# A change to a kernel

A Trainium2 kernel in Tile for eight cores. Each change is traced through the code before it is run; then its result is given, and at the end why.

## The inputs

From the reference program:

~~~python
kernel_name = 'mk_hybrid_d1_jaxref_r8_379b2b'
~~~

The reference program's inputs, by name, type and shape, before any split over the cores:

~~~text
L0_attn_a_x: bfloat16 [4, 512, 128]
L0_attn_a_Wq: bfloat16 [128, 128]
L0_attn_a_Wk: bfloat16 [128, 128]
L0_attn_a_Wv: bfloat16 [128, 128]
L0_attn_a_Wo: bfloat16 [128, 128]
L0_attn_a_bo: bfloat16 [128]
L0_attn_b_A: bfloat16 [256, 16]
L0_attn_b_Bm: bfloat16 [256, 16]
L0_attn_b_Cm: bfloat16 [16, 256]
L0_attn_b_Dv: bfloat16 [256]
L0_attn_b_W_dt: bfloat16 [256, 1]
L0_attn_b_conv_w: bfloat16 [256, 1, 3]
L0_attn_b_W_in: bfloat16 [512, 128]
L0_attn_b_W_out: bfloat16 [128, 256]
L0_ffn_Wg: bfloat16 [8, 128]
L0_ffn_bg: bfloat16 [8]
L0_ffn_bias: bfloat16 [8]
L0_ffn_W1: bfloat16 [8, 512, 128]
L0_ffn_b1: bfloat16 [8, 512]
L0_ffn_W2: bfloat16 [8, 128, 512]
L0_ffn_b2: bfloat16 [8, 128]
L0_ffn_Ws1: bfloat16 [512, 128]
L0_ffn_bs1: bfloat16 [512]
L0_ffn_Ws2: bfloat16 [128, 512]
L0_ffn_bs2: bfloat16 [128]
~~~

## The kernel

This version passes the check below.

~~~python
import ml_dtypes
import numpy as np
from concourse import bass, mybir
from concourse.kernels.custom_comms.operand import DstId, remote_transfer
from concourse.libnrt import (
    PhysicalAddress,
    get_dma_mask_from_physical,
    logical_to_physical_core_id,
)
BF = mybir.dt.bfloat16
F32 = mybir.dt.float32
AF = mybir.ActivationFunctionType
OP = mybir.AluOpType
AX = mybir.AxisListType
EPS = 1e-5
THR = 1.0
K_ID, K_NEG, K_HM, K_DM, K_N = 0, 128, 256, 272, 288
C_I0, C_I1, C_COS1, C_SIN1, C_N1 = 0, 128, 256, 768, 1280
D_COS2, D_SIN2, D_SOB, D_SPA, D_SOA, D_SPB, D_SIG, D_N2 = 0, 384, 768, 770, 772, 774, 776, 784
SLOTS = ((3, 1), (0, 1), (2, 0), (3, 2), (1, 0))
def input_shard_spec():
    return {"L0_attn_a_x": (("core_a", "core_b"), None, None)}
def build_consts():
    k = np.zeros((128, K_N), np.float32)
    k[:, K_ID : K_ID + 128] = np.eye(128)
    k[:, K_NEG : K_NEG + 128] = np.tril(np.full((128, 128), -80000.0), -1)
    for h in range(16):
        k[h * 8 : h * 8 + 8, K_HM + h] = 1
        for o in (0, 8):
            k[(64 if h < 8 else 0) + h % 8 + o, K_DM + h] = 1
    c1 = np.zeros((2, 128, C_N1), np.float32)
    c2 = np.zeros((2, 128, D_N2), np.float32)
    inv = 1.0 / 10000.0 ** (np.arange(0, 8, 2, dtype=np.float32) / 8)
    for s in range(2):
        c1[s, :, C_I0 : C_I0 + 128] = np.eye(128) * (1 - s)
        c1[s, :, C_I1 : C_I1 + 128] = np.eye(128) * s
        def table(fn, slots):
            pos = np.concatenate([SLOTS[i][s] * 128 + np.arange(128, dtype=np.float32) for i in slots])
            return fn(pos[None, :] * inv[(np.arange(128) % 8) // 2][:, None])
        c1[s, :, C_COS1 : C_COS1 + 512] = table(np.cos, (0, 1, 1, 2))
        c1[s, :, C_SIN1 : C_SIN1 + 512] = table(np.sin, (0, 1, 1, 2))
        c2[s, :, D_COS2 : D_COS2 + 384] = table(np.cos, (3, 3, 4))
        c2[s, :, D_SIN2 : D_SIN2 + 384] = table(np.sin, (3, 3, 4))
        if s == 0:
            c2[s, 0, D_SPA + 1] = 1
            c2[s, 1, D_SPB + 0] = 1
        else:
            c2[s, 1, D_SPA + 0] = 1
            c2[s, 0, D_SPB + 1] = 1
            c2[s, 0, D_SOB + 1] = 1
            c2[s, 127, D_SOA + 0] = 1
        c2[s, :, D_SIG] = s
        c2[s, :, D_SIG + 1] = 1 - s
    cv = lambda a: a.astype(ml_dtypes.bfloat16)
    return cv(k), cv(c1.reshape(256, C_N1)), cv(c2.reshape(256, D_N2))
def send_arms(tc):
    for arm in tc.SwitchCoreId([mybir.EngineType.Pool], n=512):
        rank = arm.logical % 8
        base = arm.logical - rank
        def to(r, base=base, arm=arm):
            dst = logical_to_physical_core_id(base + r, arm.node_id_4, trn_type="TRN2")
            pa = PhysicalAddress.from_phys(dst)
            src = logical_to_physical_core_id(arm.logical, arm.node_id_4, trn_type="TRN2")
            mask = get_dma_mask_from_physical(src, dst)
            return DstId(rid=pa.rid, pnc=pa.pnc), [1 << b for b in range(16) if mask >> b & 1]
        yield rank, to
def kernel(tc, ins, outs):
    nc = tc.nc
    x = ins["L0_attn_a_x"]
    out = outs[0]
    P = lambda n: ins["L0_attn_a_" + n]
    S = lambda n: ins["L0_attn_b_" + n]
    Fi = lambda n: ins["L0_ffn_" + n]
    k0, k1, k2 = build_consts()
    kc0 = nc.inline_tensor(k0, "kc0")
    kc1 = nc.inline_tensor(k1, "kc1")
    kc2 = nc.inline_tensor(k2, "kc2")
    ydr = nc.dram_tensor("ydr", [4, 512, 128], BF)
    V, A, G, T, SP = nc.vector, nc.scalar, nc.gpsimd, nc.tensor, nc.sync
    with (
        tc.manual_schedule(),
        tc.sbuf_pool(name="w", bufs=1) as wp,
        tc.sbuf_pool(name="t", bufs=2) as tp,
        tc.sbuf_pool(name="h", bufs=5) as hp,
        tc.sbuf_pool(name="p", bufs=4) as pp_,
        tc.psum_pool(name="big", bufs=2) as pbig,
        tc.psum_pool(name="sa", bufs=2) as psa,
        tc.psum_pool(name="sb", bufs=2) as psb,
    ):
        cnt = [0]
        def big():
            cnt[0] += 1
            return pbig.tile([128, 1024], F32, name=f"big{cnt[0]}", tag="big")
        def sm(j, dt=F32):
            cnt[0] += 1
            return (psa, psb)[j].tile([128, 512 if dt == F32 else 1024], dt, name=f"s{cnt[0]}", tag=f"s{j}")
        def W(shape, dt, name):
            return wp.tile(shape, dt, name=name)
        def mm(o, l, r, st=True, sp=True):
            return T.matmul(o, lhsT=l, rhs=r, start=st, stop=sp, skip_group_check=True)
        xb = W([128, 4, 128], BF, "xb")
        kc = W([128, K_N], BF, "kc")
        c1 = W([128, C_N1], BF, "c1")
        c2 = W([128, D_N2], BF, "c2")
        wT = W([128, 4, 128], BF, "wT")
        W1T = W([128, 9, 512], BF, "W1T")
        W2T = W([128, 4, 9, 128], BF, "W2T")
        WinT = W([128, 512], BF, "WinT")
        w0 = W([128, 9, 512], BF, "w0")
        WoutT = W([128, 2, 128], BF, "WoutT")
        CmT = W([128, 2, 16], BF, "CmT")
        SP.dma_start(out=xb[:], in_=x[0].rearrange("(b p) d -> p b d", p=128))
        for i, n in enumerate(("Wq", "Wk", "Wv")):
            SP.dma_start_transpose(out=wT[:, i : i + 1, :], in_=P(n)[:, :])
        SP.dma_start_transpose(out=W1T[:, 8:9, :], in_=Fi("Ws1")[:, :])
        SP.dma_start_transpose(
            out=W1T[:, 0:8, :].rearrange("p e h -> p (e h)").unsqueeze(1),
            in_=Fi("W1")[:, :, :].rearrange("e h d -> (e h) d"),
        )
        SP.dma_start_transpose(out=wT[:, 3:4, :], in_=P("Wo")[:, :])
        SP.dma_start_transpose(out=W2T[:, :, 8, :], in_=Fi("Ws2")[:, :])
        for a in range(3):
            SP.dma_start(
                out=w0[:, 3 * a : 3 * a + 3, :].rearrange("p e h -> p (e h)"),
                in_=W1T[0:1, 3 * a : 3 * a + 3, :].rearrange("p e h -> p (e h)").unsqueeze(1).to_broadcast([1, 128, 1536]),
            )
        SP.dma_start_transpose(out=WinT[:].unsqueeze(1), in_=S("W_in")[:, :])
        SP.dma_start_transpose(out=WoutT[:], in_=S("W_out")[:, :])
        SP.dma_start_transpose(out=CmT[:], in_=S("Cm")[:, :])
        SP.dma_start_transpose(
            out=W2T[:, :, 0:8, :].rearrange("p a e d -> p a (e d)"),
            in_=Fi("W2")[:, :, :].rearrange("e d h -> (e d) h"),
        )
        s_ = A.partition_id() & 1
        A.dma_start(out=c1[:], in_=kc1[bass.ds(s_ * 128, 128), :])
        A.preload_act_table(AF.Exp)
        A.dma_start(out=c2[:], in_=kc2[bass.ds(s_ * 128, 128), :])
        G.dma_start(out=kc[:], in_=kc0[:, :])
        boB = W([128, 128], BF, "boB")
        G.dma_start(out=boB[:], in_=P("bo")[:].partition_broadcast(128))
        Wgn = W([8, 128], BF, "Wgn")
        G.dma_start(out=Wgn[:], in_=Fi("Wg")[:, :])
        gb = W([8, 2], BF, "gb")
        G.dma_start(out=gb[:, 0:1], in_=Fi("bg")[:].unsqueeze(1))
        G.dma_start(out=gb[:, 1:2], in_=Fi("bias")[:].unsqueeze(1))
        mhalf = W([128, 4], F32, "mhalf")
        V.memset(mhalf[:], -0.5)
        wz = W([128, 512], BF, "wz")
        V.memset(wz[:], 0.0)
        warm = sm(1)
        def keep_warm(n, to=None):
            for _ in range(n):
                mm((to or warm)[:, 0:512], wz[:, 0:128], wz[:])
        keep_warm(9)
        b2z = W([128, 128], BF, "b2z")
        V.memset(b2z[:], 0.0)
        CmZ = W([128, 2, 256], BF, "CmZ")
        V.memset(CmZ[:], 0.0)
        Va = W([128, 5, 16, 9], BF, "Va")
        V.memset(Va[:, 0:3, :, 8:9], 1.0)
        QA = W([128, 16, 256], BF, "QA")
        QB = W([128, 16, 128], BF, "QB")
        KL = W([128, 256], BF, "KL")
        KH = W([128, 2, 256], BF, "KH")
        V.memset(QA[64:128, 0:8, :], 0.0)
        V.memset(QB[64:128, 0:8, :], 0.0)
        G.memset(KL[64:128, :], 0.0)
        G.memset(KH[0:64, 1, :], 0.0)
        A.copy(out=QA[0:64, 8:16, :], in_=wz[0:64, 0:256].unsqueeze(1).to_broadcast([64, 8, 256]))
        gram = sm(1)
        for i in range(2):
            mm(gram[:, i * 128 : (i + 1) * 128], wT[:, i, :], wT[:, i, :])
        gsq = W([128, 256], BF, "gsq")
        A.activation(out=gsq[:], in_=gram[:, 0:256], func=AF.Square)
        A.copy(out=QB[0:64, 8:16, :], in_=wz[0:64, 0:128].unsqueeze(1).to_broadcast([64, 8, 128]))
        def stats(src, nb, tag):
            st = tp.tile([128, nb, 6], F32, name=f"st{tag}", tag=f"st{nb}")
            mv = tp.tile([128, nb, 2], F32, name=f"mv{tag}", tag=f"mv{nb}")
            rs = tp.tile([128, nb], F32, name=f"rs{tag}", tag=f"rs{nb}")
            for j in range(nb):
                V.bn_stats(out=st[:, j, :], in_=src[:, j, :])
            for j in range(nb):
                V.bn_aggr(out=mv[:, j, :], in_=st[:, j, :])
            V.tensor_scalar(out=rs[:], in0=mv[:, :, 1], scalar1=EPS, scalar2=None, op0=OP.add)
            G.tensor_tensor(out=rs[:], in0=rs[:], in1=mhalf[:, 0:nb], op=OP.pow)
            return mv, rs
        def normed(dst, src, mv, rs, j):
            return V.tensor_scalar(
                out=dst, in0=src, scalar1=mv[:, j, 0:1], scalar2=rs[:, j : j + 1], op0=OP.subtract, op1=OP.mult
            )
        ident = kc[:, K_ID : K_ID + 128]
        lo = stats(xb[:, 0:2, :], 2, "a0")
        hi = stats(xb[:, 2:4, :], 2, "a1")
        HM = W([128, 16, 128], BF, "HM")
        G.tensor_copy(out=HM[:], in_=kc[:, K_HM : K_HM + 16].unsqueeze(2).to_broadcast([128, 16, 128]))
        AB = W([128, 2, 2, 16], BF, "AB")
        G.dma_start(out=AB[:, 0], in_=S("A")[:, :].rearrange("(a p) n -> p a n", p=128))
        G.dma_start(out=AB[:, 1], in_=S("Bm")[:, :].rearrange("(a p) n -> p a n", p=128))
        Wdt = W([128, 2, 2], BF, "Wdt")
        G.dma_start(out=Wdt[:, 0, :], in_=S("W_dt")[:, :].rearrange("(a p) o -> p (a o)", p=128))
        G.dma_start(out=Wdt[:, 1, :], in_=S("Dv")[:].rearrange("(a p) -> p a", p=128))
        cwB = W([128, 256, 3], BF, "cwB")
        G.dma_start(
            out=cwB[:].rearrange("p e k -> p (e k)"),
            in_=S("conv_w")[:, :, :].rearrange("e o k -> (e o k)").partition_broadcast(128),
        )
        DvB = W([128, 256], BF, "DvB")
        G.dma_start(out=DvB[:], in_=S("Dv")[:].partition_broadcast(128))
        Winn = W([128, 2, 128], BF, "Winn")
        G.dma_start(out=Winn[:], in_=S("W_in")[256:512, :].rearrange("(a p) d -> p a d", p=128))
        xh = W([128, 4, 128], BF, "xh")
        def norm_in(*blocks):
            for b in blocks:
                normed(xh[:, b, :], xb[:, b, :], *(lo, hi)[b // 2], b % 2)
        norm_in(0, 1)
        wR = W([128, 2, 64, 2], BF, "wR")
        wv = wT[:, 0:2, :].rearrange("p w (i two) -> p w i two", two=2)
        V.tensor_scalar(out=wR[:, :, :, 0], in0=wv[:, :, :, 1], scalar1=-1.0, scalar2=None, op0=OP.mult)
        V.tensor_copy(out=wR[:, :, :, 1], in_=wv[:, :, :, 0])
        norm_in(3, 2)
        wq, wk = wT[:, 0, :], wT[:, 1, :]
        wqr, wkr = (wR[:, i].rearrange("p i t -> p (i t)") for i in range(2))
        sg = W([128, 2], F32, "sg")
        V.tensor_copy(out=sg[:], in_=c2[:, D_SIG : D_SIG + 2])
        for i in range(2):
            V.tensor_copy(out=Va[:, 3 + i, :, 8:9], in_=sg[:, i : i + 1].unsqueeze(1).to_broadcast([128, 16, 1]))
        Fq = sm(1)
        for i in range(2):
            mm(Fq[:, i * 16 : (i + 1) * 16], gsq[:, i * 128 : (i + 1) * 128], kc[:, K_HM : K_HM + 16], i == 0, True)
        ones = W([128, 1], BF, "ones")
        V.memset(ones[:], 1.0)
        Fm = W([128, 2, 16], BF, "Fm")
        Fs = W([1, 32], F32, "Fs")
        ok = W([1, 16], F32, "ok")
        safe = W([1, 1], mybir.dt.int32, "safe")
        xs1 = big()
        xs2 = sm(0)
        for i in (1, 0, 2, 3, 4):
            o = xs1[:, i * 128 : (i + 1) * 128] if i < 3 else xs2[:, (i - 3) * 128 : (i - 2) * 128]
            b0, b1 = SLOTS[i]
            mm(o, xh[:, b0, :], c1[:, C_I0 : C_I0 + 128], True, False)
            mm(o, xh[:, b1, :], c1[:, C_I1 : C_I1 + 128], False, True)
        V.tensor_tensor(
            out=Fm[:], in0=Fq[:, 0:32].rearrange("p (i h) -> p i h", i=2),
            in1=kc[:, K_HM : K_HM + 16].unsqueeze(1).to_broadcast([128, 2, 16]), op=OP.mult,
        )
        Ft = sm(1)
        mm(Ft[0:1, 0:32], ones[:], Fm[:].rearrange("p i h -> p (i h)"))
        xT1 = W([128, 384], BF, "xT1")
        xT2 = W([128, 256], BF, "xT2")
        A.copy(out=xT1[:], in_=xs1[:, 0:384])
        V.tensor_copy(out=xT2[:], in_=xs2[:, 0:256])
        V.tensor_copy(out=Fs[:], in_=Ft[0:1, 0:32])
        V.scalar_tensor_tensor(
            out=ok[:], in0=Fs[:, 0:16], scalar=(16.0 / 70.0) ** 4, in1=Fs[:, 16:32], op0=OP.mult, op1=OP.mult
        )
        V.tensor_scalar(out=ok[:], in0=ok[:], scalar1=THR, scalar2=None, op0=OP.is_le)
        V.tensor_reduce(out=safe[:], in_=ok[:], axis=AX.X, op=OP.min)
        qk1 = W([128, 512], BF, "qk1")
        q2 = W([128, 128], BF, "q2")
        pr1, pm1, pq2 = sm(1), big(), big()
        for pp, a, b in ((pr1, wqr, wkr), (pm1, wq, wk)):
            mm(pp[:, 0:256], a, xT1[:, 0:256])
            mm(pp[:, 256:512], b, xT1[:, 128:384])
        for o, a, b in ((0, wqr, wkr), (512, wq, wk)):
            mm(pq2[:, o : o + 128], a, xT2[:, 0:128])
            mm(pq2[:, o + 128 : o + 384], b, xT2[:, 0:256])
        vp = sm(0)
        for i, xv in enumerate((xT1[:, 128:256], xT1[:, 256:384], xT2[:, 0:128], xT2[:, 128:256])):
            mm(vp[:, i * 128 : (i + 1) * 128], xv, wT[:, 2, :])
        vh = lambda i: vp[:, i * 128 : (i + 1) * 128].rearrange("p (h d) -> p h d", h=16)
        r1 = [W([128, 512], BF, f"r1{i}") for i in range(3)]
        r2 = [W([128, 384], BF, f"r2{i}") for i in range(4)]
        A.copy(out=r1[0][:], in_=pr1[:])
        V.tensor_tensor(out=r1[1][:], in0=pm1[:, 0:512], in1=c1[:, C_COS1 : C_COS1 + 512], op=OP.mult)
        safe_r = nc.values_load(
            safe[0:1, 0:1], engines=[mybir.EngineType.PE, mybir.EngineType.DVE],
            skip_runtime_bounds_check_because="only compared with zero",
        )
        V.tensor_tensor(out=r1[2][:], in0=r1[0][:], in1=c1[:, C_SIN1 : C_SIN1 + 512], op=OP.mult)
        V.tensor_tensor(out=qk1[:], in0=r1[1][:], in1=r1[2][:], op=OP.add)
        A.copy(out=r2[0][:], in_=pq2[:, 0:384])
        A.copy(out=r2[1][:], in_=pq2[:, 512:896])
        G.tensor_copy(out=KH[:, 0, :], in_=qk1[:, 256:512])
        def rope2():
            V.tensor_tensor(out=r2[2][:], in0=r2[0][:], in1=c2[:, D_SIN2 : D_SIN2 + 384], op=OP.mult)
            V.tensor_tensor(out=r2[3][:], in0=r2[1][:], in1=c2[:, D_COS2 : D_COS2 + 384], op=OP.mult)
            V.tensor_tensor(out=q2[:], in0=r2[2][:, 0:128], in1=r2[3][:, 0:128], op=OP.add)
            V.tensor_tensor(out=KL[0:64, :], in0=r2[2][0:64, 128:384], in1=r2[3][0:64, 128:384], op=OP.add)
            V.tensor_tensor(out=KH[64:128, 1, :], in0=r2[2][64:128, 128:384], in1=r2[3][64:128, 128:384], op=OP.add)
        def half(h0):
            return slice(0, 64) if h0 < 8 else slice(64, 128)
        def maskA(h0, n):
            r = half(h0)
            V.tensor_tensor(
                out=QA[r, h0 : h0 + n, :].rearrange("p h (b c) -> p h b c", b=2),
                in0=qk1[r, 0:256].rearrange("p (b c) -> p b c", b=2).unsqueeze(1).to_broadcast([64, n, 2, 128]),
                in1=HM[r, h0 : h0 + n, :].unsqueeze(2).to_broadcast([64, n, 2, 128]),
                op=OP.mult,
            )
        def maskB(h0, n):
            r = half(h0)
            V.tensor_tensor(
                out=QB[r, h0 : h0 + n, :], in0=q2[r, :].unsqueeze(1).to_broadcast([64, n, 128]),
                in1=HM[r, h0 : h0 + n, :], op=OP.mult,
            )
        keys = [
            [c[:, i * 128 : (i + 1) * 128] for c in cs for i in range(2)]
            for cs in ((qk1[:, 256:512], KL[:]), (KH[:, 0, :], KH[:, 1, :]))
        ]
        K_A, K_O2, K_B, K_O1 = range(4)
        neg = kc[:, K_NEG : K_NEG + 128]
        def softexp(sp, name):
            pT = pp_.tile([128, 8, 128], BF, name=name, tag="pT")
            A.activation(out=pT[:].rearrange("p u c -> p (u c)"), in_=sp[:], func=AF.Exp, scale=0.125)
            return pT
        def scoresA(g):
            sp = big()
            for i in range(4):
                h = 4 * g + i
                kk = keys[h // 8]
                mm(sp[:, i * 256 : i * 256 + 128], kk[K_A], QA[:, h, 128:256], True, False)
                mm(sp[:, i * 256 : i * 256 + 128], ident, neg, False, True)
                mm(sp[:, i * 256 + 128 : i * 256 + 256], kk[K_O2], QA[:, h, 0:128])
            return sp
        def valuesA(g, pT):
            for i in range(4):
                h = 4 * g + i
                mm(oA[:, :, h, :], pT[:, 2 * i + 1, :], Va[:, 3:5, h, :], g == 0 and i == 0, False)
                mm(oA[:, 0, h, :], pT[:, 2 * i, :], Va[:, 0, h, :], False, True)
        keysB = (K_A, K_B, K_O1)
        def scoresB(g):
            sp = big()
            for i in range(8):
                h, k = divmod(8 * g + i, 3)
                mm(sp[:, i * 128 : (i + 1) * 128], keys[h // 8][keysB[k]], QB[:, h, :], True, k != 1)
                if k == 1:
                    mm(sp[:, i * 128 : (i + 1) * 128], ident, neg, False, True)
            return sp
        def valuesB(g, pT):
            for i in range(8):
                h, k = divmod(8 * g + i, 3)
                mm(oB[:, h, :], pT[:, i, :], Va[:, k, h, :], g == 0 and i == 0, k == 2)
        x1 = W([128, 2, 128], F32, "x1")
        obs = W([128, 16, 9], F32, "obs")
        WgT = W([128, 8], BF, "WgT")
        Wg2 = W([8, 128], BF, "Wg2")
        gc = W([8, 1], F32, "gc")
        def gate_weights():
            V.tensor_copy(out=gc[:], in_=Wgn[:, 0:1])
            V.tensor_scalar(out=Wg2[:], in0=Wgn[:], scalar1=gc[:], scalar2=None, op0=OP.subtract)
            V.tensor_tensor(out=Wg2[:, 0:1], in0=gb[:, 0:1], in1=gb[:, 1:2], op=OP.add)
            pt = sm(0, BF)
            T.transpose(out=pt[:, 0:8], in_=Wg2[:], identity=ident[0:8, 0:8])
            V.tensor_copy(out=WgT[:], in_=pt[:, 0:8])
        A.copy(out=Va[:, 0, :, 0:8], in_=vh(0))
        for i in range(2):
            A.activation(out=Va[:, 3 + i, :, 0:8], in_=vh(1), func=AF.Copy, scale=sg[:, i : i + 1])
        A.copy(out=Va[:, 1:3, :, 0:8], in_=vp[:, 256:512].rearrange("p (b h d) -> p b h d", b=2, h=16))
        def true_max():
            MA = W([128, 256], BF, "MA")
            MB = W([128, 512], BF, "MB")
            for h in range(0, 16, 4):
                maskA(h, 4)
            rope2()
            maskB(0, 8)
            maskB(8, 8)
            pt = sm(1, BF)
            T.transpose(out=pt[:, 0:128], in_=neg, identity=ident)
            V.memset(MB[:], 0.0)
            V.tensor_copy(out=MA[:, 0:128], in_=pt[:, 0:128])
            V.tensor_copy(out=MB[:, 256:384], in_=pt[:, 0:128])
            for o, c in ((MA, 1), (MB, 0)):
                V.tensor_scalar(
                    out=o[:, 128:256], in0=sg[:, c : c + 1].to_broadcast([128, 128]), scalar1=-80000.0, scalar2=None,
                    op0=OP.mult,
                )
            bt = big()
            mx = W([128, 3, 16], F32, "mx")
            for g in range(4):
                for i in range(4):
                    o = bt[:, i * 256 : (i + 1) * 256]
                    mm(o, QA[:, 4 * g + i, 128:256], qk1[:, 256:512], True, False)
                    mm(o, ident, MA[:], False, True)
                V.tensor_reduce(
                    out=mx[:, 0, 4 * g : 4 * g + 4], in_=bt[:].rearrange("p (i c) -> p i c", i=4), axis=AX.X, op=OP.max
                )
            for g in range(8):
                for i in range(2):
                    o = bt[:, i * 512 : (i + 1) * 512]
                    q = QB[:, 2 * g + i, :]
                    mm(o[:, 0:256], q, qk1[:, 256:512], True, False)
                    mm(o[:, 256:512], q, KL[:] if g < 4 else KH[:, 1, :], False, False)
                    mm(o, ident, MB[:], False, True)
                V.tensor_reduce(
                    out=mx[:, 1, 2 * g : 2 * g + 2], in_=bt[:].rearrange("p (i c) -> p i c", i=2), axis=AX.X, op=OP.max
                )
            V.tensor_scalar(out=mx[:, 2, :], in0=mx[:, 0, :], scalar1=sg[:, 0:1], scalar2=None, op0=OP.mult)
            V.scalar_tensor_tensor(
                out=mx[:, 2, :], in0=mx[:, 1, :], scalar=sg[:, 1:2], in1=mx[:, 2, :], op0=OP.mult, op1=OP.add
            )
            MT = W([128, 3, 128], BF, "MT")
            V.memset(MT[:], 0.0)
            for c, h in ((64, 0), (0, 8)):
                V.tensor_scalar(out=MT[:, :, c : c + 8], in0=mx[:, :, h : h + 8], scalar1=-1.0, scalar2=None, op0=OP.mult)
                V.scalar_tensor_tensor(
                    out=MT[:, :, c + 8 : c + 16], in0=mx[:, :, h : h + 8], scalar=-1.0, in1=MT[:, :, c : c + 8],
                    op0=OP.mult, op1=OP.subtract,
                )
            pt = sm(1, BF)
            for i in range(3):
                T.transpose(out=pt[:, i * 128 : (i + 1) * 128], in_=MT[:, i, :], identity=ident)
            for r, h in ((slice(64, 80), slice(0, 8)), (slice(0, 16), slice(8, 16))):
                for i, o in enumerate((QA[:, :, 128:256], QB[:, :, :], QA[:, :, 0:128])):
                    V.tensor_tensor(
                        out=o[r, h, :], in0=pt[r, i * 128 : (i + 1) * 128].unsqueeze(1).to_broadcast([16, 8, 128]),
                        in1=kc[r, K_DM + h.start : K_DM + h.stop].unsqueeze(2).to_broadcast([16, 8, 128]), op=OP.mult,
                    )
            V.memset(qk1[64:80, 256:512], 1.0)
            V.memset(KL[64:80, :], 1.0)
            V.memset(KH[0:16, :, :], 1.0)
        with tc.If(safe_r == 0):
            true_max()
        maskA(0, 2)
        maskA(2, 2)
        sp_next = scoresA(0)
        maskA(4, 4)
        maskA(8, 4)
        maskA(12, 4)
        rope2()
        maskB(0, 8)
        maskB(8, 8)
        ovA = sm(0)
        oA = ovA[:, 0:288].rearrange("p (b h d) -> p b h d", b=2, h=16)
        ovB = sm(1)
        oB = ovB[:, 0:144].rearrange("p (h d) -> p h d", h=16)
        W1p = W([128, 9, 512], BF, "W1p")
        units = [(e, t) for e in range(9) for t in range(4)]
        groups = [units[i : i + 8] for i in range(0, 36, 8)]
        xt = [[W([128, 128], BF, f"xt{f}{j}") for j in range(2)] for f in range(2)]
        wr = [[W([128, 128], BF, f"wr{f}{j}") for j in range(2)] for f in range(2)]
        def frames():
            for f in range(2):
                for j in range(2):
                    G.memset(xt[f][j][:, 0:1], 1.0)
                    G.memset(wr[f][j][:], 0.0)
                    G.memset(wr[f][j][:, 8:9], 1.0)
        def post_attn(j):
            rec = tp.tile([128, 16, 1], F32, name=f"rec{j}", tag="rec")
            at = tp.tile([128, 128], BF, name=f"at{j}", tag="at")
            if j == 0:
                o = oA[:, 0]
            else:
                tot = W([128, 16, 9], F32, "tot")
                V.tensor_tensor(out=tot[:], in0=oB, in1=obs[:], op=OP.add)
                o = tot[:]
            V.reciprocal(out=rec[:], in_=o[:, :, 8:9])
            V.tensor_tensor(
                out=at[:].rearrange("p (h d) -> p h d", h=16), in0=o[:, :, 0:8], in1=rec[:].to_broadcast([128, 16, 8]),
                op=OP.mult,
            )
            if j == 0:
                V.tensor_copy(out=obs[:], in_=oA[:, 1])
            yield
            pt = sm(j, BF)
            T.transpose(out=pt[:, 0:128], in_=at[:], identity=ident)
            atT = tp.tile([128, 128], BF, name=f"atT{j}", tag="atT")
            V.tensor_copy(out=atT[:], in_=pt[:, 0:128])
            yield
            po = sm(j)
            b0, b1 = SLOTS[3 if j else 1]
            mm(po[:, 0:128], c1[:, C_I0 : C_I0 + 128], xb[:, b0, :], True, False)
            mm(po[:, 0:128], c1[:, C_I1 : C_I1 + 128], xb[:, b1, :], False, False)
            mm(po[:, 0:128], atT[:], wT[:, 3, :], False, True)
            V.tensor_tensor(out=x1[:, j, :], in0=po[:, 0:128], in1=boB[:], op=OP.add)
        class FFN:
            def __init__(self, f, j, xin, xout):
                self.f, self.j, self.xin, self.xout = f, j, xin, xout
                self.tag = f"{f}{j}"
                self.hs, self.hb, self.po = {}, {}, {}
                self.side = []
            def norm(self):
                f, j = self.f, self.j
                mv, rs = stats(self.xin[:, j : j + 1, :], 1, "f" + self.tag)
                yield
                normed(xt[f][j][:, 1:128], self.xin[:, j, 1:128], mv, rs, 0)
                yield
                pt = sm(j, BF)
                T.transpose(out=pt[:, 0:128], in_=xt[f][j][:], identity=ident)
                self.xT = W([128, 128], BF, f"xT{self.tag}")
                V.tensor_copy(out=self.xT[:], in_=pt[:, 0:128])
            def logits(self):
                j = self.j
                lg = sm(j)
                mm(lg[:, 0:8], self.xT[:], WgT[:])
                self.ls = tp.tile([128, 8], F32, name=f"ls{self.tag}", tag="ls")
                self.m8 = tp.tile([128, 8], F32, name=f"m8{self.tag}", tag="m8")
                V.tensor_copy(out=self.ls[:], in_=lg[:, 0:8])
                V.max(out=self.m8[:], in_=self.ls[:])
            def gates_a(self):
                self.th = th = tp.tile([128, 8], F32, name=f"th{self.tag}", tag="th")
                A.activation(out=th[:], in_=self.ls[:], func=AF.Tanh, scale=0.5)
            def gates(self):
                f, j, th = self.f, self.j, self.th
                self.wf = W([128, 8], F32, f"wf{self.tag}")
                self.sum = W([128, 128], F32, f"acc{self.tag}")
                V.tensor_scalar(out=th[:], in0=th[:], scalar1=0.5, scalar2=0.5, op0=OP.mult, op1=OP.add)
                V.scalar_tensor_tensor(
                    out=self.wf[:], in0=self.ls[:], scalar=self.m8[:, 1:2], in1=th[:], op0=OP.is_ge, op1=OP.mult
                )
                V.tensor_copy(out=wr[f][j][:, 0:8], in_=self.wf[:])
            def gates_T(self):
                f, j = self.f, self.j
                pw = sm(1 - j, BF)
                T.transpose(out=pw[:, 0:128], in_=wr[f][j][:], identity=ident)
                self.wrT = W([128, 128], BF, f"wrT{self.tag}")
                V.tensor_copy(out=self.wrT[:], in_=pw[:, 0:128])
            def up(self, g):
                self.up_mm(g)
                self.up_act(g)
            def up_mm(self, g, lo=0, hi=8):
                hb = self.hb[g] = big()
                for i, (e, t) in enumerate(groups[g]):
                    if lo <= i < hi:
                        mm(hb[:, i * 128 : (i + 1) * 128], W1p[:, e, t * 128 : (t + 1) * 128], self.xT[:])
            def up_act(self, g, lo=0, hi=8):
                hi, hb = min(hi, len(groups[g])), self.hb[g]
                if lo == 0:
                    self.ht = hp.tile([128, 8, 128], BF, name=f"h{self.tag}{g}", tag="h")
                ht = self.ht
                A.activation(
                    out=ht[:, lo:hi, :].rearrange("p i c -> p (i c)"), in_=hb[:, lo * 128 : hi * 128], func=AF.Gelu
                )
                for i in range(lo, hi):
                    self.hs[groups[g][i]] = ht[:, i, :]
            def mm(self, g, swap=False, apart=False):
                po = sm(self.j ^ swap)
                self.po[g] = [po[:, 0:128], (big() if apart else po)[:, 128:256]]
                es = [e for e, t in groups[g] if t == 3]
                for i, e in enumerate(es):
                    for t in range(4):
                        mm(self.po[g][i], self.hs[e, t], W2T[:, t, e, :], t == 0 and (apart or not i), t == 3 and e != 8)
                if 8 in es:
                    mm(po[:, 0:128], self.wrT[:], b2z[:], False, not self.side)
                    for s in self.side:
                        mm(po[:, 0:128], ident, s[:], False, s is self.side[-1])
            def acc_side(self, g):
                po = self.po[g]
                for i, e in enumerate([e for e, t in groups[g] if t == 3]):
                    s = W([128, 128], BF, f"sd{self.tag}{e}")
                    A.activation(
                        out=s[:], in_=po[i], func=AF.Copy, scale=self.wf[:, e : e + 1]
                    )
                    self.side.append(s)
            def acc(self, g):
                j, po = self.j, self.po[g]
                for i, e in enumerate([e for e, t in groups[g] if t == 3]):
                    o = po[i]
                    if e == 8:
                        V.tensor_tensor(out=self.xout[:, j, :], in0=o, in1=self.sum[:], op=OP.add)
                    else:
                        V.scalar_tensor_tensor(
                            out=self.sum[:], in0=o, scalar=self.wf[:, e : e + 1],
                            in1=self.sum[:] if e else self.xin[:, j, :], op0=OP.mult, op1=OP.add,
                        )
        x2 = W([128, 2, 128], F32, "x2")
        x3 = W([128, 2, 128], F32, "x3")
        x4 = W([128, 2, 128], BF, "x4")
        f1 = [FFN(0, j, x1, x2) for j in range(2)]
        f2 = [FFN(1, j, x3, x4) for j in range(2)]
        def weights1():
            for a in range(9):
                V.tensor_tensor(out=W1p[:, a, :], in0=W1T[:, a, :], in1=w0[:, a, :], op=OP.subtract)
                if a in (2, 4, 6, 7):
                    b = {2: 0, 4: 3, 6: 5, 7: 7}[a]
                    G.dma_start(
                        out=W1p[0:1, b : a + 1, :].rearrange("p e h -> p (e h)"),
                        in_=Fi("b1")[b : a + 1, :].rearrange("e h -> (e h)").unsqueeze(0),
                    )
                elif a == 8:
                    G.dma_start(out=W1p[0:1, 8, :], in_=Fi("bs1")[:].unsqueeze(0))
                yield
        def chain(*gens):
            for g in gens:
                if callable(g):
                    g()
                    yield
                else:
                    yield from g
                    yield
        Wc = W([128, 4, 256], BF, "Wc")
        WoH = W([128, 2, 128], BF, "WoH")
        wm = W([128, 1], F32, "wm")
        Wa = W([128, 128], BF, "Wa")
        Wgm = W([128, 128], BF, "Wgm")
        M1 = W([128, 128], BF, "M1")
        CmO = W([128, 128], BF, "CmO")
        zt = W([128, 2, 128], BF, "zt")
        zT = W([128, 2, 130], BF, "zT")
        stt = W([16, 2, 128, 2], F32, "stt")
        mt = [W([128, 128], BF, f"mt{j}") for j in range(2)]
        mx = W([128, 128], BF, "mx")
        EDG = [W([128, 128], BF, f"edg{j}") for j in range(2)]
        SPt = [W([16, 4], F32, f"spt{j}") for j in range(2)]
        zer = W([16, 128], F32, "zer")
        wmR = W([128, 128], BF, "wmR")
        def weights2():
            WdR = W([128, 2, 128], BF, "WdR")
            WdB = W([128, 2, 16], BF, "WdB")
            DvW = W([128, 2, 128], BF, "DvW")
            G.tensor_copy(out=WdR[:], in_=Wdt[:, 0, :].unsqueeze(2).to_broadcast([128, 2, 128]))
            G.tensor_tensor(
                out=WdB[:], in0=AB[:, 1, :, :], in1=Wdt[:, 0, :].unsqueeze(2).to_broadcast([128, 2, 16]), op=OP.mult
            )
            yield
            G.tensor_tensor(
                out=DvW[:], in0=Winn[:], in1=Wdt[:, 1, :].unsqueeze(2).to_broadcast([128, 2, 128]), op=OP.mult
            )
            G.memset(Wa[:], 0.0)
            G.memset(Wgm[:], 0.0)
            G.memset(CmO[:], 0.0)
            G.memset(mx[:], 0.0)
            G.memset(zT[:], 0.0)
            yield
            for j in range(2):
                G.memset(mt[j][:], 0.0)
                G.memset(EDG[j][:], 0.0)
                G.memset(SPt[j][:], 0.0)
            G.memset(zer[:], 0.0)
            yield
            V.tensor_reduce(out=wm[:], in_=WinT[:, 256:512], axis=AX.X, op=OP.add)
            V.tensor_scalar(out=wm[:], in0=wm[:], scalar1=1.0 / 256, scalar2=None, op0=OP.mult)
            yield
            pw = sm(0)
            for a in range(2):
                mm(pw[:, 0:16], WdR[:, a, :], AB[:, 0, a, :], a == 0, a == 1)
            for a in range(2):
                mm(pw[:, 16:32], Winn[:, a, :], WdB[:, a, :], False, a == 1)
            for a in range(2):
                mm(pw[:, 128:256], DvW[:, a, :], WoutT[:, a, :], False, a == 1)
            for a in range(2):
                mm(pw[0:16, 256:384], CmT[:, a, :], WoutT[:, a, :], False, a == 1)
            yield
            A.copy(out=M1[:], in_=pw[:, 128:256])
            A.copy(out=CmO[0:16, :], in_=pw[0:16, 256:384])
            yield
            V.tensor_copy(out=Wgm[:, 0:16], in_=pw[:, 16:32])
            V.tensor_scalar(out=Wa[:, 0:16], in0=pw[:, 0:16], scalar1=wm[:], scalar2=None, op0=OP.mult)
            yield
            G.tensor_copy(out=wmR[:], in_=wm[:].to_broadcast([128, 128]))
            for k in range(3):
                G.tensor_tensor(out=Wc[:, k, :], in0=WinT[:, 0:256], in1=cwB[:, :, k], op=OP.mult)
            G.tensor_tensor(out=Wc[:, 3, :], in0=WinT[:, 256:512], in1=DvB[:], op=OP.mult)
            G.tensor_tensor(out=Wc[:, 1, :], in0=Wc[:, 1, :], in1=Wc[:, 3, :], op=OP.subtract)
            G.tensor_scalar(out=CmZ[0:16, 1, :], in0=CmZ[0:16, 0, :], scalar1=-1.0, scalar2=None, op0=OP.mult)
            G.tensor_scalar(out=WoH[:], in0=WoutT[:], scalar1=0.5, scalar2=None, op0=OP.mult)
        steps = [("A", g) for g in range(4)] + [("B", g) for g in range(6)]
        scores = lambda t: (scoresA if t[0] == "A" else scoresB)(t[1])
        side = chain(post_attn(0), f1[0].norm())
        wgen = weights1()
        def late_loads():
            yield
            yield
            G.dma_start(out=b2z[0:8, :], in_=Fi("b2")[:, :])
            G.dma_start(out=b2z[8:9, :], in_=Fi("bs2")[:].unsqueeze(0))
            G.dma_start(out=CmZ[0:16, 0, :], in_=S("Cm")[:, :])
        lw = late_loads()
        SP.dma_start(
            out=ydr[:, :, :].rearrange("b (p c) d -> p b (c d)", p=128),
            in_=wz[:].unsqueeze(1).to_broadcast([128, 4, 512]),
        )
        w2 = weights2()
        vals = lambda t, p: (valuesA if t[0] == "A" else valuesB)(t[1], p)
        prev = None
        for i, (blk, g) in enumerate(steps):
            pT = softexp(sp_next, f"pT{i}")
            if i + 1 < len(steps):
                sp_next = scores(steps[i + 1])
            if i == 1:
                frames()
            if i == 3:
                gate_weights()
            if prev:
                vals(*prev)
            prev = ((blk, g), pT)
            for _ in range({4: 1, 5: 1, 6: 2}.get(i, 0)):
                next(side, None)
            for _ in range({3: 3, 5: 2, 6: 2}.get(i, 0)):
                next(wgen, None)
            next(lw, None)
            if i in (2, 3, 4, 7):
                next(w2, None)
            if i == 8:
                for _ in side:
                    pass
                a_ = f1[0]
        A.preload_act_table(AF.Gelu)
        vals(*prev)
        a_.up(0)
        for _ in wgen:
            pass
        zc = [zT[:, j, 1:129] for j in range(2)]
        def ssm_pre(j):
            mv, rs = stats(x2[:, j : j + 1, :], 1, f"s{j}")
            yield
            normed(zt[:, j, :], x2[:, j, :], mv, rs, 0)
            yield
            pt = sm(j, BF)
            T.transpose(out=pt[:, 0:128], in_=zt[:, j, :], identity=ident)
            V.tensor_copy(out=zc[j], in_=pt[:, 0:128])
            yield
            ap = sm(j)
            mm(ap[:, 0:128], Wa[:], zc[j])
            mm(ap[:, 128:256], wmR[:], zc[j])
            mm(ap[:, 256:384], Wgm[:], zc[j])
            dts = tp.tile([16, 128], F32, name=f"dts{j}", tag="dts")
            u = tp.tile([16, 128], F32, name=f"u{j}", tag="u")
            A.copy(out=dts[:], in_=ap[0:16, 128:256])
            yield
            V.tensor_tensor(out=u[:], in0=ap[0:16, 256:384], in1=dts[:], op=OP.mult)
            for k, d1, init in ((1, u, 0.0), (0, zer, 1.0)):
                V.tensor_tensor_scan(
                    out=stt[:, j, :, k], data0=ap[0:16, 0:128], data1=d1[:], initial=init, op0=OP.mult, op1=OP.add
                )
                yield
        def exchange(cc, j):
            for rank, to in send_arms(tc):
                d, e = to(rank ^ 1)
                me, f = to(rank)
                par = rank & 1
                sem = cc.sems[j].sem
                tr = [
                    remote_transfer(dst_ids=[d], dma_engine_mask=e[i], remote_sem=sem, src=src, dst=dst)
                    for i, (src, dst) in enumerate(
                        [(zt[0:1, j, :], EDG[j][0:1, :]), (zt[127:128, j, :], EDG[j][1:2, :])]
                    )
                ]
                so = 2 * par if j == 0 else 2 * (1 - par)
                for i, t in enumerate((d, me)):
                    m = sum([q for q in (e, f)[i] if q > e[1]][4 * i : 4 * i + 4])
                    tr.append(
                        remote_transfer(
                            dst_ids=[t], dma_engine_mask=m, remote_sem=sem, src=stt[:, j, 127, :],
                            dst=SPt[j][:, so : so + 2],
                        )
                    )
                cc.remote_dma_fused(tr)
            cc.wait_inc(cc.sems[j], 10, acquire=[EDG[j][:], SPt[j][:]])
        cr = W([16, 4], F32, "cr")
        car = W([16, 2], F32, "car")
        def carries():
            s0, s1 = sg[0:16, 0:1], sg[0:16, 1:2]
            c1_, P1, E1, P2, E2 = (SPt[0][:, 1:2], SPt[0][:, 2:3], SPt[0][:, 3:4], SPt[1][:, 0:1], SPt[1][:, 1:2])
            A.activation(out=car[:, 0:1], in_=c1_, func=AF.Copy, scale=s0)
            A.activation(out=mx[0:16, :], in_=stt[:, 0, :, 0], func=AF.Copy, scale=car[:, 0:1])
            yield
            V.scalar_tensor_tensor(out=cr[:, 0:1], in0=c1_, scalar=P1, in1=E1, op0=OP.mult, op1=OP.add)
            yield
            V.tensor_scalar(out=cr[:, 2:3], in0=cr[:, 0:1], scalar1=s0, scalar2=None, op0=OP.mult)
            yield
            V.scalar_tensor_tensor(out=cr[:, 1:2], in0=cr[:, 0:1], scalar=P2, in1=E2, op0=OP.mult, op1=OP.add)
            V.scalar_tensor_tensor(out=car[:, 1:2], in0=cr[:, 1:2], scalar=s1, in1=cr[:, 2:3], op0=OP.mult, op1=OP.add)
        def ssm_main(j, D):
            y = sm(0)[:, 0:256]
            for e in range(2):
                es = slice(e * 128, (e + 1) * 128)
                mm(y[:, es], Wc[:, 3, es], zc[j], e == 0, False)
                mm(D[:, es], Wc[:, 0, es], zT[:, j, 0:128], e == 0, False)
                mm(D[:, es], Wc[:, 1, es], zc[j], False, False)
                mm(D[:, es], Wc[:, 2, es], zT[:, j, 2:130], False, False)
            return y
        def ssm_states(j, y, D, m, last=True):
            for k, t in ((0, y), (1, D)):
                for e in range(2):
                    es = slice(e * 128, (e + 1) * 128)
                    mm(t[:, es], CmZ[:, k, es], m[:], False, last and not k)
        def ssm_state(j):
            V.scalar_tensor_tensor(
                out=mt[j][0:16, :], in0=stt[:, j, :, 0], scalar=car[:, j : j + 1], in1=stt[:, j, :, 1], op0=OP.mult,
                op1=OP.add,
            )
        def ssm_post(j, y, D):
            po = sm(j)
            hp_, o = po[:, 128:130], po[:, 0:128]
            def halos():
                so, sp_ = (D_SOB, D_SPA) if j == 0 else (D_SOA, D_SPB)
                mm(hp_, zt[:, 1 - j, :], c2[:, so : so + 2], False, False)
                mm(hp_, EDG[j][:], c2[:, sp_ : sp_ + 2], False, True)
            def copy():
                hl = tp.tile([128, 2], BF, name=f"hl{j}", tag="hl")
                V.tensor_copy(out=hl[:], in_=hp_)
                return hl
            mm(o, zc[j], ident, True, False)
            mm(o, zc[j], M1[:], False, False)
            if j:
                halos()
                yield
                hl = copy()
            else:
                mm(o, mt[0][:], CmO[:], False, False)
            ssm_states(j, y, D, mt[j] if j else mx)
            th = tp.tile([128, 256], F32, name=f"tg{j}", tag="tg")
            A.activation(out=th[:], in_=y, func=AF.Tanh, scale=0.5)
            t = tp.tile([128, 256], BF, name=f"tz{j}", tag="tz")
            if not j:
                mm(o, mx[:], CmO[:], False, False)
                yield
                V.scalar_tensor_tensor(out=t[:], in0=th[:], scalar=1.0, in1=D, op0=OP.add, op1=OP.mult)
                halos()
                hl = copy()
                yield
            for e in range(2):
                es = slice(e * 128, (e + 1) * 128)
                mm(D[:, e * 128 : e * 128 + 1], Wc[:, 0, es], hl[:, 0:1], False, False)
                mm(D[:, e * 128 + 127 : e * 128 + 128], Wc[:, 2, es], hl[:, 1:2], False, e == 1)
            c = slice(0, 128, 127 if j == 0 else 1)
            t_, th_, D_ = (a.rearrange("p (e c) -> p e c", e=2)[:, :, c] for a in (t[:], th[:], D))
            V.scalar_tensor_tensor(out=t_, in0=th_, scalar=1.0, in1=D_, op0=OP.add, op1=OP.mult)
            yield
            if j:
                mm(o, mt[1][:], CmO[:], False, False)
            yield
            for e in range(2):
                mm(o, t[:, e * 128 : (e + 1) * 128], WoH[:, e, :], False, e == 1)
            V.tensor_tensor(out=x3[:, j, :], in0=o, in1=x2[:, j, :], op=OP.add)
        def run(gen):
            for _ in gen:
                pass
        a_, b_ = f1
        side = chain(post_attn(1), f1[1].norm())
        next(side)
        a_.up(1)
        a_.logits()
        a_.gates_a()
        next(w2)
        next(side)
        next(w2)
        next(side)
        next(side)
        a_.gates()
        next(w2)
        a_.up(2)
        a_.mm(0)
        next(side)
        a_.up(3)
        a_.up(4)
        next(side)
        a_.gates_T()
        a_.mm(1)
        a_.acc(0)
        b_.up(0)
        a_.acc(1)
        a_.mm(2)
        b_.logits()
        b_.gates_a()
        a_.acc(2)
        b_.up(1)
        b_.up(2)
        a_.mm(3)
        a_.mm(4)
        a_.acc(3)
        a_.acc(4)
        run(w2)
        shared = [EDG[0][:], EDG[1][:], SPt[0][:], SPt[1][:], ydr[:, :, :]]
        with tc.collective(replica_groups=[list(range(8))], shared_outs=shared, sems=4) as cc:
            side = ssm_pre(0)
            next(side)
            b_.gates()
            b_.mm(0)
            b_.up(3)
            b_.mm(1)
            next(side)
            b_.acc(0)
            b_.up(4)
            next(side)
            b_.gates_T()
            b_.acc_side(1)
            next(side)
            b_.mm(2)
            b_.acc_side(2)
            b_.mm(3)
            run(side)
            exchange(cc, 0)
            A.copy(out=mt[0][0:16, :], in_=stt[:, 0, :, 1])
            b_.acc(3)
            wb = big()
            DA = wb[:, 512:768]
            yA = ssm_main(0, DA)
            b_.mm(4)
            b_.acc(4)
            ssm_states(0, yA, DA, mt[0], False)
            keep_warm(3, wb)
            sB = ssm_pre(1)
            next(sB)
            cg = carries()
            next(cg)
            post = ssm_post(0, yA, DA)
            next(post)
            next(sB)
            next(cg)
            next(post)
            next(sB)
            next(post)
            next(cg)
            next(sB)
            next(post)
            run(post)
            n0 = f2[0].norm()
            next(n0)
            next(sB)
            next(n0)
            run(sB)
            exchange(cc, 1)
            a_, b_ = f2
            DB = sm(1)[:, 0:256]
            yB = ssm_main(1, DB)
            keep_warm(3, big())
            run(n0)
            a_.up(0)
            post = ssm_post(1, yB, DB)
            next(post)
            a_.up_mm(1)
            def send(j):
                for rank, to in send_arms(tc):
                    d, e = to(0)
                    b, s = divmod(rank, 2)
                    blk = 3 - s if j else s
                    cc.remote_dma_fused(
                        [
                            remote_transfer(
                                dst_ids=[d], dma_engine_mask=sum(e[:8]), remote_sem=cc.sems[2 + j].sem,
                                src=x4[:, j, :], dst=ydr[b, blk * 128 : blk * 128 + 128, :],
                            )
                        ]
                    )
                    if rank == 0:
                        cc.wait_inc(cc.sems[2 + j], 64, acquire=[ydr[:, :, :]])
                SP.dma_start(out=out[:, j * 256 : j * 256 + 256, :], in_=ydr[:, j * 256 : j * 256 + 256, :])
            run(cg)
            ssm_state(1)
            next(post)
            a_.up_act(1)
            next(post)
            a_.up(2)
            a_.logits()
            a_.gates_a()
            run(post)
            n1 = b_.norm()
            next(n1)
            a_.gates()
            a_.mm(0)
            a_.up(3)
            a_.mm(1)
            next(n1)
            a_.up(4)
            a_.mm(2, True)
            run(n1)
            a_.acc(0)
            a_.acc(1)
            b_.up(0)
            b_.logits()
            b_.up_mm(1)
            b_.up_act(1)
            b_.gates_a()
            a_.mm(3)
            a_.acc(2)
            a_.gates_T()
            b_.up(2)
            a_.mm(4)
            a_.acc(3)
            a_.acc(4)
            send(0)
            b_.gates()
            b_.up(3)
            b_.mm(0)
            b_.acc(0)
            b_.up(4)
            b_.gates_T()
            b_.mm(1)
            b_.acc_side(1)
            b_.mm(2, True)
            b_.acc_side(2)
            b_.mm(3, apart=True)
            b_.acc(3)
            b_.mm(4, True)
            b_.acc(4)
            send(1)
~~~

## The check

Each version is built for the chip and then run in the instruction-level simulator with its race detector on. The run must end, and the outputs must be finite and agree with the reference within bounds. A version can fail by a data race, a semaphore race, a deadlock, NaN or inf, wrong values, a read of memory that it has not written, or a refusal by the build. The simulator fills memory that was never written with NaN and refuses most reads of bytes that still belong to an earlier tile. Tile gives a tile its slot at its first write; tiles of one tag take their slots in the order in which the code first writes them, while other ready work may be reordered; a deadlock over slots is found when the kernel is built. The race detector takes semaphore waits and drains, with what follows from them, as order. Queue order serves between TensorE's matmuls and transposes, except in the row-tile case below; on another engine it does not order a compute instruction's write after an earlier compute instruction's read, whatever the distance. It also counts as data races, when nothing orders them, two engines on one PSUM bank and 32-partition quadrant, reads included; two matmuls from different row tiles of one tiling mode into one bank and quadrant; and two Pool instructions in which different Q7 cores both read or both write the same 16 partitions, the cores being counted from each operand's start partition. A wait on an engine's compute instruction covers its earlier compute instructions. Most reads of SBUF or PSUM bytes last written under another tensor's name are refused, padding included.

## Change 1, to the kernel above

~~~diff
--- before.py
+++ after.py
@@ -84,16 +84,25 @@
         tc.sbuf_pool(name="h", bufs=5) as hp,
         tc.sbuf_pool(name="p", bufs=4) as pp_,
         tc.psum_pool(name="big", bufs=2) as pbig,
-        tc.psum_pool(name="sa", bufs=2) as psa,
-        tc.psum_pool(name="sb", bufs=2) as psb,
+        tc.psum_pool(name="sa0", bufs=1) as psa0,
+        tc.psum_pool(name="sa1", bufs=1) as psa1,
+        tc.psum_pool(name="sb0", bufs=1) as psb0,
+        tc.psum_pool(name="sb1", bufs=1) as psb1,
     ):
         cnt = [0]
         def big():
             cnt[0] += 1
             return pbig.tile([128, 1024], F32, name=f"big{cnt[0]}", tag="big")
+        turn, held = [0, 0], [False]
         def sm(j, dt=F32):
             cnt[0] += 1
-            return (psa, psb)[j].tile([128, 512 if dt == F32 else 1024], dt, name=f"s{cnt[0]}", tag=f"s{j}")
+            turn[j] = 1 if held[0] and j == 0 else 1 - turn[j]
+            k = turn[j]
+            return ((psa0, psa1), (psb0, psb1))[j][k].tile(
+                [128, 512 if dt == F32 else 1024], dt, name=f"s{cnt[0]}", tag=f"s{j}{k}"
+            )
+        def skip(j):
+            turn[j] = 1 - turn[j]
         def W(shape, dt, name):
             return wp.tile(shape, dt, name=name)
         def mm(o, l, r, st=True, sp=True):
@@ -312,16 +321,25 @@
         neg = kc[:, K_NEG : K_NEG + 128]
         def softexp(sp, name):
             pT = pp_.tile([128, 8, 128], BF, name=name, tag="pT")
-            A.activation(out=pT[:].rearrange("p u c -> p (u c)"), in_=sp[:], func=AF.Exp, scale=0.125)
+            n = 8 // len(sp)
+            for i, t in enumerate(sp):
+                A.activation(
+                    out=pT[:, i * n : (i + 1) * n, :].rearrange("p u c -> p (u c)"), in_=t[:], func=AF.Exp, scale=0.125
+                )
             return pT
+        def score_tiles(i):
+            return [sm(1), sm(1)] if i % 3 == 2 else [big()]
+        def unit(sp, u):
+            n = 8 // len(sp)
+            return sp[u // n][:, u % n * 128 : (u % n + 1) * 128]
         def scoresA(g):
-            sp = big()
+            sp = score_tiles(g)
             for i in range(4):
                 h = 4 * g + i
                 kk = keys[h // 8]
-                mm(sp[:, i * 256 : i * 256 + 128], kk[K_A], QA[:, h, 128:256], True, False)
-                mm(sp[:, i * 256 : i * 256 + 128], ident, neg, False, True)
-                mm(sp[:, i * 256 + 128 : i * 256 + 256], kk[K_O2], QA[:, h, 0:128])
+                mm(unit(sp, 2 * i), kk[K_A], QA[:, h, 128:256], True, False)
+                mm(unit(sp, 2 * i), ident, neg, False, True)
+                mm(unit(sp, 2 * i + 1), kk[K_O2], QA[:, h, 0:128])
             return sp
         def valuesA(g, pT):
             for i in range(4):
@@ -330,17 +348,17 @@
                 mm(oA[:, 0, h, :], pT[:, 2 * i, :], Va[:, 0, h, :], False, True)
         keysB = (K_A, K_B, K_O1)
         def scoresB(g):
-            sp = big()
+            sp = score_tiles(4 + g)
             for i in range(8):
                 h, k = divmod(8 * g + i, 3)
-                mm(sp[:, i * 128 : (i + 1) * 128], keys[h // 8][keysB[k]], QB[:, h, :], True, k != 1)
+                mm(unit(sp, i), keys[h // 8][keysB[k]], QB[:, h, :], True, k != 1)
                 if k == 1:
-                    mm(sp[:, i * 128 : (i + 1) * 128], ident, neg, False, True)
+                    mm(unit(sp, i), ident, neg, False, True)
             return sp
         def valuesB(g, pT):
             for i in range(8):
                 h, k = divmod(8 * g + i, 3)
-                mm(oB[:, h, :], pT[:, i, :], Va[:, k, h, :], g == 0 and i == 0, k == 2)
+                mm(oB[:, h, :], pT[:, i, :], Va[:, k, h, :], False, k == 2)
         x1 = W([128, 2, 128], F32, "x1")
         obs = W([128, 16, 9], F32, "obs")
         WgT = W([128, 8], BF, "WgT")
@@ -423,17 +441,17 @@
             true_max()
         maskA(0, 2)
         maskA(2, 2)
-        sp_next = scoresA(0)
+        sps = [scoresA(0)]
         maskA(4, 4)
         maskA(8, 4)
         maskA(12, 4)
         rope2()
         maskB(0, 8)
         maskB(8, 8)
-        ovA = sm(0)
-        oA = ovA[:, 0:288].rearrange("p (b h d) -> p b h d", b=2, h=16)
-        ovB = sm(1)
-        oB = ovB[:, 0:144].rearrange("p (h d) -> p h d", h=16)
+        turn[0], held[0] = 1, True
+        ov = psa0.tile([128, 512], F32, name="ov", tag="s00")
+        oA = ov[:, 0:288].rearrange("p (b h d) -> p b h d", b=2, h=16)
+        oB = ov[:, 288:432].rearrange("p (h d) -> p h d", h=16)
         W1p = W([128, 9, 512], BF, "W1p")
         units = [(e, t) for e in range(9) for t in range(4)]
         groups = [units[i : i + 8] for i in range(0, 36, 8)]
@@ -673,9 +691,11 @@
         vals = lambda t, p: (valuesA if t[0] == "A" else valuesB)(t[1], p)
         prev = None
         for i, (blk, g) in enumerate(steps):
-            pT = softexp(sp_next, f"pT{i}")
-            if i + 1 < len(steps):
-                sp_next = scores(steps[i + 1])
+            if i == 0:
+                sps.append(scores(steps[1]))
+            pT = softexp(sps[i], f"pT{i}")
+            if i + 2 < len(steps):
+                sps.append(scores(steps[i + 2]))
             if i == 1:
                 frames()
             if i == 3:
@@ -696,6 +716,7 @@
                 a_ = f1[0]
         A.preload_act_table(AF.Gelu)
         vals(*prev)
+        held[0] = False
         a_.up(0)
         for _ in wgen:
             pass
@@ -958,12 +979,14 @@
             a_.acc(0)
             a_.acc(1)
             b_.up(0)
+            skip(1)
             b_.logits()
             b_.up_mm(1)
             b_.up_act(1)
             b_.gates_a()
             a_.mm(3)
             a_.acc(2)
+            skip(1)
             a_.gates_T()
             b_.up(2)
             a_.mm(4)
~~~

### Trace

1. Hunks in order.
 a. Pools `sa`/`sb` (`bufs=2`) become `psa0, psa1, psb0, psb1` (`bufs=1`). `sm(j)` picks a bank by `turn[j]`. `skip(j)` flips a turn. `held` pins `sm(0)` to bank 1.
 b. `softexp` takes a list of tiles. `score_tiles(i)` gives two `sm(1)` tiles when `i % 3 == 2`, else one `big()`. `scoresA` and `scoresB` address through `unit`.
 c. `valuesB` loses its `start`.
 d. `sps` replaces `sp_next`. One tile `ov`, tag `s00`, carries both `oA` and `oB`.
 e. The loop runs scores two steps ahead.
 f. `held[0] = False` follows the last `vals`.
 g. Two `skip(1)` calls are added in the second FFN.

2. Space. `big` is 2 × 4 KiB per partition and the four one-bank pools are 4 × 2 KiB, so 16 KiB or eight banks: exactly PSUM. A BF `sm` tile is 1024 × 2 B, also one bank. SBUF gains nothing.

3. Indexing. For a big, `n = 8 // 1 = 8` and `unit` gives `sp[0][:, u*128:...]`, as before. For a pair, `n = 4`: unit 3 is columns 384:512 of tile 0 and unit 4 is columns 0:128 of tile 1. `softexp` writes `pT[:, 0:4]` from 512 columns, then `pT[:, 4:8]`. All 512 columns of each tile are written first, so no unwritten byte is read. A start flag clears the bits of the whole bank, but each masked unit gets its `neg` matmul right after its own start. TensorE finishes in program order, so that sum survives.

4. Does `oB` without a start flag add onto stale data? `ov` uses columns 0:432 of one bank. The first matmul, `valuesA(0)` with `g == 0 and i == 0`, clears the bits of the whole bank on all four quadrants, columns 288:432 included. Nothing else starts in that bank while `ov` lives. For each head the `k = 0` matmul then finds clear bits and overwrites; `k = 1, 2` add. For g=0, i=0..7 gives h,k = (0,0)…(2,1), and g=1 begins at (2,2), which adds onto head 2. The last, g=5, i=7, is unit 47 = (15,2). The Trainium skill's PSUM page gives this idiom: only the first matmul carries the flag and later groups use disjoint columns. The former start in `valuesB(0)` would now clear bits in the shared bank; its removal is consistent.

5. Does VectorE reading `oA` collide with TensorE writing `oB` in the same bank? At i=4 `vals(*prev)` runs `valuesA(3)`, then `next(side)` emits the reciprocal, the multiply and the `obs` copy. At i=5 `valuesB(0)` writes columns 288 onward. Both touch the single tile `ov`, and Tile serialises two engines on one bank within a tensor, so the matmul waits for the `obs` copy. Two live tiles never share a bank. The copy precedes `valuesB(0)` in the program, so no cycle arises.

6. Order of scores and bigs. Scores 0, 1 are bigs, 2 a pair, 3, 4 bigs, 5 a pair, 6, 7 bigs, 8 a pair, 9 a big. Trip 0 emits scores 1, exp 0, scores 2. Trip 1: exp 1, then scores 3 in the slot of 0. Trip 3: exp 3, then scores 5 in the pair that exp 2 read. Trip 6: exp 6, scores 8 after exp 5. Trip 7: scores 9 after exp 6. Trips 8 and 9 append nothing. No other big is asked for in the loop, and `a_.up(0)` comes after exp 9. `pT` i is used at trip i+1, within four slots.

7. A `bufs=1` bank can deadlock when a new tile is written before the older tile's last reader, so every turn must be followed. `sm(1)` up to the loop: warm 1, gram 0, Fq 1, Ft 0, pr1 1, the two `pt` of `true_max` 0 and 1, then three pairs 0,1. It ends at 1. `sm(0)`: xs2 1, vp 0, then `ov` in bank 0; the `vp` copies into `Va` precede `ov`. While held, gate `pt`, attention `pt`, `po` and norm `pt` all take bank 1, each read before the next.

8. First FFN. `next(side)` reads `oB` into `tot` before `a_.logits()` takes `s00`. Then `pw` takes s01, and its last read is before `a_.mm(0)` (s00). Post-attention uses s10, s11; norm s10; `gates_T` s11. `a_.mm(1)` takes s01 after `pw`. `mm(2)` takes s00 after `acc(0)`, `mm(3)` s01 after `acc(1)`, `mm(4)` s00 after `acc(2)`. `b_.logits` takes s10.

9. SSM part. `b_.mm(0)` s11, `mm(1)` s10; `pt` s01, `gates_T` s00, `ap` s01. `mm(2)` takes s11 after `acc(0)`, `mm(3)` s10 after `acc_side(1)`. `yA` takes s00. `mm(4)` takes s11 after `acc_side(2)`. `po` of `ssm_post(0)` takes s01 after the scans on `ap`. For j=1: `pt` s10, `ap` s11, `DB` s10, `yB` s00 after the Tanh read `yA`. The norm `pt` takes s01 after `x3`. `po` takes s11 after `run(sB)`. All released in time.

10. Second FFN, where the skips sit. `a_.logits` takes s00 after the Tanh on `yB`. `a_.mm(0)` s01, `a_.mm(1)` s00. `a_.mm(2, True)` takes s10 after `DB`'s last read and holds it until `a_.acc(2)`. The norm `pt` takes s11. Without a skip `b_.logits()` would take s10 ahead of `acc(2)` and block; `skip(1)` sends it to s11. `mm(3)` takes s01 after `acc(0)`. The second skip puts `gates_T` in s11, whose logits are read. `a_.mm(4)` takes s00. Then `b_.mm(0)` s10, `gates_T` s01, `b_.mm(1)` s11, `mm(2, True)` s00, `mm(3)` s10, `mm(4, True)` s01, each after its predecessor's accumulate. No cycle.

11. Remaining places. Scores read `QA`, `QB`, `KL` and `KH`, all written before the loop. Eight-partition transposes share a bank with full-height matmuls only across a release through VectorE. No collective, semaphore or Pool line changes.

12. Weighing. No fault was found. The riskiest new access is `valuesB(0)` writing `ov` while VectorE has just read `oA` from that bank; the single `ov = psa0.tile(...)` closes it, since Tile orders that pair. The next riskiest, the fixed bank turns, closes at the first `skip(1)`. The forecast is a pass.

Verdict before the run: it passes the check (chance of passing: 88 in 100).

### Result

The version passed the check.

## Why change 1 passed

A near version deadlocked:

~~~text
concourse.bass_interp.DeadlockException: Deadlock detected!
Tile s82_2395 (needed by I-2396, InstMatmult from kernel.py::107) is waiting for a slot of tag 's10' of pool 'sb0' (bufs=1); all of that tag's slots are held by s79_2367.
If the tiles on a line above must be live at the same time, raise bufs= for their tag or give some of them another tag.
Core 0, ins I-2399, InstTensorCopy from kernel.py::514 deadlocked waiting for instruction I-2396, InstMatmult from kernel.py::107 to complete in instruction I-2399
Core 0, ins I-2400, InstMax from kernel.py::515 deadlocked waiting for instruction I-2399, InstTensorCopy from kernel.py::514 to complete in instruction I-2400
[cut]
~~~

From that version to this one:

~~~diff
--- before.py
+++ after.py
@@ -102,4 +102,6 @@
                 [128, 512 if dt == F32 else 1024], dt, name=f"s{cnt[0]}", tag=f"s{j}{k}"
             )
+        def skip(j):
+            turn[j] = 1 - turn[j]
         def W(shape, dt, name):
             return wp.tile(shape, dt, name=name)
@@ -978,4 +980,5 @@
             a_.acc(1)
             b_.up(0)
+            skip(1)
             b_.logits()
             b_.up_mm(1)
@@ -984,4 +987,5 @@
             a_.mm(3)
             a_.acc(2)
+            skip(1)
             a_.gates_T()
             b_.up(2)
~~~

The tightest place is `b_.logits()` in the second FFN. Each `sm` bank now has its own tag with `bufs=1`, so a tile written there must wait until the previous tile of that tag has had its last reader. `a_.mm(2, True)` takes `s10`; the norm transpose of `run(n1)` takes `s11`. The alternation would next give `s10` to the logits. The holder's last reader is `a_.acc(2)`, written after `b_.logits()`. The logits copy into `self.ls` and `V.max` are written ahead of that accumulate, and `tc.manual_schedule()` keeps VectorE's instructions in written order. Logits matmul, copy and accumulate would then wait in a circle.

`skip(1)` before `b_.logits()` flips the turn, so the logits take `s11`, whose transpose was already copied out by `run(n1)`.

The near version lacks that line. It also lacks the second `skip(1)`, which comes after `a_.acc(2)` and has no part in this circle. Its message says tile `s82_2395` waits for tag `s10`, held by `s79_2367`. Counting `sm` and `big` calls back from it (`s80` the transpose, 81 the `big` of `b_.up(0)`) makes s79 the tile of `a_.mm(2, True)`, and I-2399 and I-2400 are the logits copy and max behind I-2396. The message gives the one slot and its holder; that a tile keeps its slot until its last access is Tile's rule, and the place of `a_.acc(2)` behind the copy comes from the code, since the printed lines do not name it. Tile found it while building, so nothing reached a chip.

The trace in hindsight. The forecast was right. Step 10 decided it: it said that without a skip the logits "would take s10 ahead of `acc(2)` and block", and the near version's message shows the block on `s10`. Its closing "each after its predecessor's accumulate" is false for two tiles: `b_.mm(1)` in s11 and `b_.mm(4, True)` in s01 both follow a `gates_T` transpose, released by the copy into `wrT`. The conclusion stands, since both copies are written earlier. The recounted banks of steps 7 to 9 agree with the code. Step 12 ranked `ov` above the bank turns; the near run shows the turns were the place that broke. No run shows `ov` breaking. The pass settles the open question of slot cycles; for the chip it settles nothing.

To carry over. When a two-slot PSUM pool is split into one-slot tags chosen by a turn counter, list the bank of every later call and check that the holder's last reader is written before the next tile of that tag, above all where a swapped call holds a bank across another block's tiles.
